# A change to a kernel

A Trainium2 kernel in raw Bass. Each change is traced through the code before it is run; then its result is given, and at the end why.

## The inputs

The reference program's inputs, by name, type and shape:

~~~text
r_user_dense: float32 [2048, 25]
r_user_id: int32 [2048]
r_item_id: int32 [2048]
r_item_category: int32 [2048]
r_item_dur_bkt: int32 [2048]
r_item_dense: float32 [2048, 3]
r_history_seq: int32 [2048, 200]
L0_rec_user_W: float32 [25000, 64]
L0_rec_item_W: float32 [62500, 64]
L0_rec_cat_W: float32 [1000, 16]
L0_rec_dur_W: float32 [20, 8]
L0_rec_hist_W: float32 [62501, 64]
L0_rec_aW0: float32 [256, 64]
L0_rec_ab0: float32 [64]
L0_rec_aW1: float32 [64, 32]
L0_rec_ab1: float32 [32]
L0_rec_aW2: float32 [32, 1]
L0_rec_ab2: float32 [1]
L0_rec_mW0: float32 [244, 256]
L0_rec_mb0: float32 [256]
L0_rec_mW1: float32 [256, 128]
L0_rec_mb1: float32 [128]
L0_rec_mW2: float32 [128, 1]
L0_rec_mb2: float32 [1]
~~~

## The kernel

This version passes the check below. Parts that the changes do not touch are left out, as marked.

~~~python
from contextlib import ExitStack
import concourse.bass as bass
from concourse import mybir
F32 = mybir.dt.float32
I32 = mybir.dt.int32
ALU = mybir.AluOpType
ACT = mybir.ActivationFunctionType
AX = mybir.AxisListType
P = 128
SLOTS = 8
PAIRS = SLOTS // 2
MASKED = -1.0e9
ABSENT = -3.0e9
TAKEN = -3.0e38
def build(nc, a, out):
    B, L = a["history"].shape
    LAST = a["hist_W"].shape[0] - 1
    D = a["hist_W"].shape[1]
    G = B // P
    MAXC = L // SLOTS
    DUMMY = 4
    NK = (G * MAXC + MAXC) * SLOTS
    NU, NI = a["user_W"].shape[0], a["item_W"].shape[0]
    NC_, DC = a["cat_W"].shape
    ND, DD = a["dur_W"].shape
    H1, H2 = a["aW1"].shape
    FU, FI = a["user_dense"].shape[1], a["item_dense"].shape[1]
    M0, M1 = a["mW1"].shape
    X_USER, X_ITEM, X_CAT = 0, D, 2 * D
    X_DUR = X_CAT + DC
    X_UD = X_DUR + DD
    X_ID = X_UD + FU
    X_POOL = X_ID + FI
    XW = X_POOL + D
    XB = XW - P
    N = PAIRS * P
    AW = D + 1
    assert B % P == 0 and L % SLOTS == 0 and 2 * D == P and 4 * H2 == P and M0 == 2 * P and M1 == P
    ctx = ExitStack()
    with ctx:
        def sb(name, shape, dt=F32):
            return ctx.enter_context(nc.sbuf_tensor(name, shape, dt))
        def psum(name, shape):
            return ctx.enter_context(nc.psum_tensor(name, shape, F32))
        def sem(name):
            return ctx.enter_context(nc.semaphore(name))
# ... lines 47 to 54 left out
        chunks_i2 = sb("chunks_i2", [G, 1], I32)
        chunks_f = sb("chunks_f", [G, 1])
        plan = sb("plan", [1, 64], I32)
        ident = sb("ident", [P, P])
        scan = sb("scan", [G, 2 * G + 1])
        key = sb("key", [P, L])
        key_wrap = sb("key_wrap", [P, L])
        key_neg = sb("key_neg", [P, L])
        top8 = sb("top8", [P, SLOTS])
        top8_row = sb("top8_row", [P, SLOTS])
        rows_all = sb("rows_all", [P, NK], I32)
        vals_all = sb("vals_all", [P, NK])
        keep_all = sb("keep_all", [P, NK])
        pen_all = sb("pen_all", [P, NK])
        pen_pad = sb("pen_pad", [P, L])
        n_real = sb("n_real", [P, 1])
        n_last = sb("n_last", [P, G + 1])
        has_last = sb("has_last", [P, 1])
        has_pen = sb("has_pen", [P, 1])
        last_kept = sb("last_kept", [P, 1])
        last_start = sb("last_start", [P, G + 1])
        last_score = sb("last_score", [P, G + 1])
        idx = [sb(f"idx{p}", [P, SLOTS], I32) for p in range(2)]
        hist_in = sb("hist_in", [P, 2, SLOTS, D])
        hist_pe = sb("hist_pe", [P, SLOTS * D])
        rows_x = sb("rows_x", [P, 2, SLOTS + 1, AW])
        hT = sb("hT", [P, N])
        pT = sb("pT", [P, N])
        h1 = sb("h1", [P, N])
        h2 = sb("h2", [P, N // 2])
        score9 = sb("score9", [P, SLOTS + 1])
        neg_max = sb("neg_max", [P, 1])
        e9 = sb("e9", [P, SLOTS + 1])
        prod = sb("prod", [P, SLOTS + 1, AW])
        inv_sum = sb("inv_sum", [P, 1])
        itemT = sb("itemT", [P, G * P])
        x_all = sb("x_all", [P, G + 1, XW])
# ... lines 92 to 109 left out
        b0 = sb("b0", [P, 1])
        b1 = sb("b1", [P, 1])
        b2 = sb("b2", [P, 1])
# ... lines 113 to 120 left out
        psT = psum("psT", [P, 512])
        psL1 = psum("psL1", [P, 512])
        psL2 = psum("psL2", [P, 512])
        psS = psum("psS", [P, 512])
# ... lines 125 to 140 left out
        plan_ready = sem("plan_ready")
        w_ready = sem("w_ready")
        sorted_ = sem("sorted_")
        sorting = sem("sorting")
        sort_step = sem("sort_step")
        prep_step = sem("prep_step")
        fin_step = sem("fin_step")
        soft_step = sem("soft_step")
# ... lines 149 to 151 left out
        landed = sem("landed")
        copied = sem("copied")
        transposed = sem("transposed")
        hT_ready = sem("hT_ready")
        pT_ready = sem("pT_ready")
        l1_done = sem("l1_done")
        h1_ready = sem("h1_ready")
        l2_done = sem("l2_done")
        h2_ready = sem("h2_ready")
        scored = sem("scored")
        scores_read = sem("scores_read")
        masked = sem("masked")
        weighted = sem("weighted")
        pooled = sem("pooled")
# ... lines 166 to 176 left out
        stored = sem("stored")
        def grouped(ap):
            return ap.rearrange("(p g) f -> p g f", g=G)
        def load_plan(eng, g):
            n = eng.value_load(plan[0:1, bass.ds(g, 1)], min_val=1, max_val=MAXC)
            before = eng.value_load(plan[0:1, bass.ds(g + 32, 1)], min_val=0, max_val=G * MAXC)
            return n, before
        block = ctx.enter_context(nc.Block())
        N_CONST, N_WEIGHT, N_DENSE = 2, 22, 2
        @block.sync
        def _(sp):
# ... lines 188 to 191 left out
            sp.dma_start(scan[:, :], a["scan"]).then_inc(consts_loaded, 16)
            sp.wait_ge(zeroed, 1)
            sp.dma_start(x_all[:, 1:G + 1, X_UD:X_UD + FU], grouped(a["user_dense"])).then_inc(dense_loaded, 16)
            sp.dma_start(x_all[:, 1:G + 1, X_ID:X_ID + FI], grouped(a["item_dense"])).then_inc(dense_loaded, 16)
            sp.wait_ge(plan_ready, 1)
            total = sp.value_load(plan[0:1, 32 + G:33 + G], min_val=G, max_val=G * MAXC)
            halves = sp.snap((total + 1) // 2)
            for p in range(2):
                sp.wait_ge(sorted_, p + 1)
                sp.dma_start(idx[p][:, :], rows_all[:, p * SLOTS:(p + 1) * SLOTS]).then_inc(idx_loaded[p], 16)
            with sp.Fori(0, halves) as i:
                for p in range(2):
                    sp.wait_ge(gathered[p], (i + 1) * (16 * SLOTS))
                    sp.sem_inc(landed, 1)
                    sp.wait_ge(sorted_, i * 2 + (3 + p))
                    sp.dma_start(idx[p][:, :], rows_all[:, bass.ds(i * (2 * SLOTS) + (2 + p) * SLOTS, SLOTS)]
                                 ).then_inc(idx_loaded[p], 16)
            last = sp.snap(halves * 16 + 16)
            for p in range(2):
                sp.wait_ge(idx_loaded[p], last)
            sp.wait_ge(probs_ready, 1)
            sp.dma_start(out.rearrange("(p g) -> p g", g=G), probs[:, :]).then_inc(stored, 16)
            sp.wait_ge(stored, 16)
        @block.gpsimd
        def _(pool):
            def rows(table, ids, dst):
                return pool.indirect_dma_start(
                    out=dst, out_offset=None, in_=table, in_offset=bass.IndirectOffsetOnAxis(ap=ids, axis=0))
# ... lines 220 to 223 left out
            for g in range(G):
                rows(a["user_W"], row_ids[:, 0, g:g + 1], x_all[:, g + 1, X_USER:X_USER + D]).then_inc(side_gathered, 16)
                rows(a["cat_W"], row_ids[:, 2, g:g + 1], x_all[:, g + 1, X_CAT:X_CAT + DC]).then_inc(side_gathered, 16)
                rows(a["dur_W"], row_ids[:, 3, g:g + 1], x_all[:, g + 1, X_DUR:X_DUR + DD]).then_inc(side_gathered, 16)
            pool.wait_ge(plan_ready, 1)
            total = pool.value_load(plan[0:1, 32 + G:33 + G], min_val=G, max_val=G * MAXC)
            with pool.Fori(0, pool.snap((total + 1) // 2)) as i:
                for p in range(2):
                    pool.wait_ge(idx_loaded[p], (i + 1) * 16)
                    pool.wait_ge(copied, i * 4 + (2 * p + 2))
                    pool.sem_inc(begun, 1)
                    for j in range(SLOTS):
# ... lines 236 to 240 left out
        def _(act):
# ... lines 242 to 245 left out
            def load(dst, src):
                act.dma_start(dst, src).then_inc(weights_loaded, 16)
                return 1
# ... lines 249 to 286 left out
            def mlp(slot, g1):
                act.wait_ge(dense_loaded, 16 * N_DENSE)
                act.wait_ge(x_ready, g1)
                act.activation(x_pe[:, :], x_all[:, slot, :] if isinstance(slot, int)
                               else x_all[:, bass.ds(slot, 1), :].rearrange("p o f -> p (o f)"),
                               ACT.Copy).then_inc(x_copied, 1)
                act.wait_ge(xT_done, g1)
                act.activation(xT[:, 0:P], psX[:, 0:P], ACT.Copy)
                act.activation(xT[0:XB, P:2 * P], psX[0:XB, P:2 * P], ACT.Copy).then_inc(xT_ready, 1)
                act.wait_ge(m0_done, g1)
                act.activation(m0[:, 0:P], psM0[:, 0:P], ACT.Relu, bias=mb0[:, 0:1])
                act.activation(m0[:, P:2 * P], psM0[:, P:2 * P], ACT.Relu, bias=mb0[:, 1:2]).then_inc(m0_ready, 1)
                act.wait_ge(m1_done, g1)
                act.activation(m1[:, :], psM1[:, 0:P], ACT.Relu, bias=mb1[:, :]).then_inc(m1_ready, 1)
                act.wait_ge(y_done, g1)
                dst = logits[:, slot:slot + 1] if isinstance(slot, int) else logits[:, bass.ds(slot, 1)]
                act.activation(dst, psY[:, 0:1], ACT.Copy).then_inc(y_read, 1)
            act.wait_ge(plan_ready, 1)
            act.wait_ge(side_gathered, 16 * 3 * G)
            with act.Fori(0, G) as g:
                chunks, before = load_plan(act, g)
                with act.Fori(0, chunks) as c:
                    t = act.snap(before + c)
                    half = act.snap(t % 2)
                    act.wait_ge(landed, t + 1)
                    act.wait_ge(transposed, t + 1)
                    src = hist_in[:, bass.ds(half, 1), :, :].rearrange("p o j d -> p (o j) d")
                    act.activation(hist_pe[:, :].rearrange("p (j d) -> p j d", d=D), src, ACT.Copy
                                   ).then_inc(copied, 1)
                    act.wait_ge(pooled, t + 1)
                    act.activation(rows_x[:, bass.ds(half, 1), 0:SLOTS, 0:D].rearrange("p o j d -> p (o j) d"),
                                   src, ACT.Copy).then_inc(copied, 1)
                    act.wait_ge(transposed, t + 2)
                    act.activation(hT[:, :], psT[:, :], ACT.Copy).then_inc(hT_ready, 1)
                    act.wait_ge(l1_done, t + 1)
                    act.activation(h1[:, :], psL1[:, :], ACT.Relu, bias=b0[:, :]).then_inc(h1_ready, 1)
                    act.wait_ge(l2_done, t + 1)
                    act.activation(h2[:, :], psL2[:, 0:N // 2], ACT.Relu, bias=b1[:, :]).then_inc(h2_ready, 1)
                    act.wait_ge(masked, t + 1)
                    act.activation(e9[:, :], score9[:, :], ACT.Exp, bias=neg_max[:, :]).then_inc(weighted, 1)
                mlp(g, g + 1)
            mlp(G, G + 1)
# ... lines 329 to 331 left out
        def _(pe):
# ... lines 333 to 342 left out
            for r in range(G // 4):
# ... lines 344 to 356 left out
                for q in range(4):
                    ins = pe.matmul(psS[:, 16 + 4 * r + q:17 + 4 * r + q], hl2[:, q * P:(q + 1) * P], w2[0:H2, 0:1],
                                    start=True, stop=True)
                ins.then_inc(setup_pe, 1)
            pe.wait_ge(w_ready, 1 + G // 4)
            pe.sem_inc(transposed, 1)
            def mlp(g1):
                pe.wait_ge(x_copied, g1)
                pe.transpose(psX[:, 0:P], x_pe[:, 0:P], ident[:, :])
                pe.transpose(psX[0:XB, P:2 * P], x_pe[:, P:XW], ident[:, :]).then_inc(xT_done, 1)
                pe.wait_ge(xT_ready, g1)
                for h in range(2):
                    pe.matmul(psM0[:, h * P:(h + 1) * P], mw0[:, 0, h * P:(h + 1) * P], xT[:, 0:P],
                              start=True, stop=False)
                    ins = pe.matmul(psM0[:, h * P:(h + 1) * P], mw0[0:XB, 1, h * P:(h + 1) * P], xT[0:XB, P:2 * P],
                                    start=False, stop=True)
                ins.then_inc(m0_done, 1)
                pe.wait_ge(m0_ready, g1)
                for h in range(2):
                    ins = pe.matmul(psM1[:, 0:P], mw1[:, h, :], m0[:, h * P:(h + 1) * P],
                                    start=(h == 0), stop=(h == 1))
                ins.then_inc(m1_done, 1)
                pe.wait_ge(m1_ready, g1)
                pe.matmul(psY[:, 0:1], m1[:, :], mw2[:, :], start=True, stop=True).then_inc(y_done, 1)
            pe.wait_ge(plan_ready, 1)
            with pe.Fori(0, G) as g:
                chunks, before = load_plan(pe, g)
                item = itemT[:, bass.ds(g * P, P)].rearrange("p (o n) -> p o n", o=1).broadcast_to([P, PAIRS, P])
                with pe.Fori(0, chunks) as c:
                    t = pe.snap(before + c)
                    pe.wait_ge(copied, t * 2 + 5)
                    for q in range(PAIRS):
                        ins = pe.transpose(psT[:, q * P:(q + 1) * P], hist_pe[:, q * P:(q + 1) * P], ident[:, :])
                    ins.then_inc(transposed, 1)
                    pe.matmul(psL1[:, :].rearrange("p (q n) -> p q n", q=PAIRS), w_item[:, :], item,
                              start=True, stop=False)
                    pe.wait_ge(hT_ready, t + 1)
                    pe.matmul(psL1[:, :], w_hist[:, :], hT[:, :], start=False, stop=False)
                    pe.wait_ge(pT_ready, t + 1)
                    pe.matmul(psL1[:, :], w_prod[:, :], pT[:, :], start=False, stop=True).then_inc(l1_done, 1)
                    pe.wait_ge(h1_ready, t + 1)
                    for u in range(2):
                        ins = pe.matmul(psL2[u * 2 * H2:(u + 1) * 2 * H2, 0:2 * P], w1[:, :],
                                        h1[:, u * 2 * P:(u + 1) * 2 * P], start=True, stop=True)
                    ins.then_inc(l2_done, 1)
                    pe.wait_ge(h2_ready, t + 1)
                    pe.wait_ge(scores_read, t + 1)
# ... lines 404 to 411 left out
        def _(dve):
            step = [0]
            def chain(ins):
                step[0] += 1
                ins.then_inc(setup_dve, 1)
                dve.wait_ge(setup_dve, step[0])
            dve.memset(x_all[:, :, :], 0.0)
# ... lines 419 to 422 left out
            dve.memset(vals_all[:, :], 0.0)
# ... lines 424 to 448 left out
            chain(dve.tensor_scalar(chunks_f[:, :], chunks_i2[:, :], 1.0, None, ALU.max))
            assert step[0] == 7
            dve.wait_ge(setup_pe, 2)
            chain(dve.tensor_copy(plan[:, 0:G], psX[0:1, P:P + G]))
            dve.tensor_copy(plan[:, 32:33 + G], psX[0:1, P + G:P + 2 * G + 1]).then_inc(plan_ready, 1)
            dve.wait_ge(plan_ready, 1)
            PREP = 10
            def prepare(g, n0):
                ids = hist_ids[:, bass.ds(g, 1), :].rearrange("p o l -> p (o l)")
                dve.wait_ge(prep_step, n0)
                dve.tensor_scalar(key_wrap[:, :], ids, 0.0, float(LAST + 1), ALU.is_lt, ALU.mult
                                  ).then_inc(prep_step, 1)
                dve.wait_ge(prep_step, n0 + 1)
                dve.scalar_tensor_tensor(out=key_neg[:, :], in0=ids, scalar=-1.0, in1=key_wrap[:, :],
                                         op0=ALU.mult, op1=ALU.subtract).then_inc(prep_step, 1)
                dve.wait_ge(prep_step, n0 + 2)
                dve.tensor_scalar(key_wrap[:, :], key_neg[:, :], float(LAST), float(LAST), ALU.add, ALU.min
                                  ).then_inc(prep_step, 1)
                dve.wait_ge(prep_step, n0 + 3)
                dve.scalar_tensor_tensor(out=key[:, :], in0=ids, scalar=0.0, in1=key_wrap[:, :],
                                         op0=ALU.is_equal, op1=ALU.add).then_inc(prep_step, 1)
                dve.wait_ge(prep_step, n0 + 4)
                dve.tensor_scalar(key_neg[:, :], key[:, :], 0.0, None, ALU.is_gt).then_inc(prep_step, 1)
                dve.wait_ge(prep_step, n0 + 5)
                dve.tensor_reduce(n_real[:, :], key_neg[:, :], AX.X, ALU.add).then_inc(prep_step, 1)
                dve.wait_ge(prep_step, n0 + 6)
                dve.tensor_scalar(n_last[:, bass.ds(g, 1)], n_real[:, :], -1.0, float(L), ALU.mult, ALU.add)
                dve.tensor_scalar(has_last[:, :], n_real[:, :], float(L), None, ALU.is_lt).then_inc(prep_step, 1)
                dve.wait_ge(prep_step, n0 + 7)
                dve.tensor_scalar(has_pen[:, :], has_last[:, :], -ABSENT, ABSENT, ALU.mult, ALU.add
                                  ).then_inc(prep_step, 1)
                dve.tensor_tensor(last_kept[:, :], last_score[:, bass.ds(g, 1)], has_last[:, :], ALU.mult
                                  ).then_inc(prep_step, 1)
                dve.wait_ge(prep_step, n0 + 9)
                dve.tensor_tensor(last_start[:, bass.ds(g, 1)], last_kept[:, :], has_pen[:, :], ALU.add
                                  ).then_inc(prep_step, 1)
            def sort(before, chunks, prepared):
                with dve.Fori(0, chunks) as c:
                    k = dve.snap(before + c)
                    dve.wait_ge(prep_step, prepared)
                    dve.wait_ge(sort_step, k * 4 + 4)
                    dve.sem_inc(sorting, 1)
                    flat = bass.ds(k * SLOTS, SLOTS)
                    dve.max(top8[:, :], key[:, :]).then_inc(sort_step, 1)
                    dve.wait_ge(sort_step, k * 4 + 5)
                    dve.tensor_scalar(top8_row[:, :], top8[:, :], -1.0, float(LAST), ALU.mult, ALU.add
                                      ).then_inc(sort_step, 1)
                    dve.tensor_scalar(vals_all[:, flat], top8[:, :], 1.0, None, ALU.mult).then_inc(sort_step, 1)
                    dve.match_replace(key[:, :], top8[:, :], key[:, :], TAKEN).then_inc(sort_step, 1)
                    dve.wait_ge(sort_step, k * 4 + 8)
                    dve.tensor_scalar(rows_all[:, flat], top8_row[:, :], 0.0, float(LAST), ALU.max, ALU.min
                                      ).then_inc(sorted_, 1)
            def masks(before, n0, k_end):
                span = bass.ds(before * SLOTS, L)
                dve.wait_ge(sorted_, k_end)
                dve.tensor_scalar(pen_all[:, span], vals_all[:, span], 0.0, ABSENT, ALU.is_le, ALU.mult
                                  ).then_inc(prep_step, 1)
                dve.tensor_scalar(pen_pad[:, :], vals_all[:, span], float(LAST), MASKED, ALU.is_gt, ALU.mult
                                  ).then_inc(prep_step, 1)
                dve.wait_ge(prep_step, n0 + 2)
                dve.tensor_tensor(pen_all[:, span], pen_all[:, span], pen_pad[:, :], ALU.add
                                  ).then_inc(prep_step, 1)
                dve.wait_ge(prep_step, n0 + 3)
                dve.tensor_scalar(keep_all[:, span], pen_all[:, span], 0.0, None, ALU.is_equal
                                  ).then_inc(prep_step, 1)
            dve.wait_ge(weights_loaded, 16 * (N_WEIGHT + 13))
            dve.tensor_tensor(w_hist[:, :], w_hist[:, :], w_diff[:, :], ALU.add)
# ... lines 516 to 519 left out
            for r in range(G // 4):
                dve.wait_ge(setup_act, 3 * r + 2)
                dve.tensor_copy(itemT[D:P, r * N:(r + 1) * N], psT[0:D, :]).then_inc(w_ready, 1)
            dve.wait_ge(setup_pe, 4 * (G // 4) + 3)
            chain(dve.tensor_scalar(last_score[:, 0:G], psS[:, 16:16 + G], b2[:, :], None, ALU.add))
            def load_next(g):
                n = dve.value_load(plan[0:1, bass.ds(g, 1)], min_val=1, max_val=MAXC)
                b = dve.value_load(plan[0:1, bass.ds(g + 32, 1)], min_val=0, max_val=G * MAXC)
                return n, b
            dve.sem_inc(sort_step, 4)
            with dve.Fori(0, 1) as z:
                n0_, b0_ = load_next(z)
                prepare(z, z * (PREP + 4) + 1)
                sort(b0_, n0_, z + PREP + 1)
                masks(b0_, z * (PREP + 4) + 1 + PREP, n0_ + b0_)
            dve.sem_inc(scores_read, 1)
            dve.sem_inc(pooled, 2)
            def finish(slot, half, n0):
                acc = rows_x[:, bass.ds(half, 1), SLOTS, :].rearrange("p o f -> p (o f)")
                dve.wait_ge(fin_step, n0)
                dve.reciprocal(inv_sum[:, :], acc[:, D:AW]).then_inc(fin_step, 1)
                dve.wait_ge(fin_step, n0 + 1)
                dst = x_all[:, slot, X_POOL:XW] if isinstance(slot, int) else \
                    x_all[:, bass.ds(slot, 1), X_POOL:XW].rearrange("p o f -> p (o f)")
                dve.tensor_scalar(dst, acc[:, 0:D], inv_sum[:, :], None, ALU.mult).then_inc(x_ready, 1)
                return acc
            dve.sem_inc(fin_step, 1)
            with dve.Fori(0, G) as g:
                chunks, before = load_plan(dve, g)
                start = dve.snap(before % 2)
                dve.wait_ge(pooled, before + 2)
                acc = finish(g, start, g * 3 + 1)
                dve.wait_ge(x_ready, g + 1)
                dve.tensor_scalar(acc, last_row[:, :], n_last[:, bass.ds(g, 1)], None, ALU.mult).then_inc(fin_step, 1)
                dve.tensor_scalar(score9[:, SLOTS:SLOTS + 1], last_start[:, bass.ds(g, 1)], 1.0, None, ALU.mult
                                  ).then_inc(fin_step, 1)
                n1, b1_ = load_next(g + 1)
                prepare(g + 1, (g + 1) * (PREP + 4) + 1)
                sort(b1_, n1, (g + 1) * (PREP + 4) + (1 + PREP))
                masks(b1_, (g + 1) * (PREP + 4) + (1 + PREP), n1 + b1_)
                with dve.Fori(0, chunks) as c:
                    t = dve.snap(before + c)
                    half = dve.snap(t % 2)
                    other = dve.compute_val(dve.snap((t + 1) % 2))
                    flat = bass.ds(t * SLOTS, SLOTS)
                    dve.wait_ge(hT_ready, t + 1)
                    item = itemT[:, bass.ds(g * P, P)].rearrange("p (o n) -> p o n", o=1).broadcast_to([P, PAIRS, P])
                    dve.tensor_tensor(pT[:, :].rearrange("p (q n) -> p q n", q=PAIRS),
                                      psT[:, :].rearrange("p (q n) -> p q n", q=PAIRS), item, ALU.mult
                                      ).then_inc(pT_ready, 1)
                    dve.wait_ge(scored, t + 1)
                    dve.wait_ge(fin_step, g * 3 + 4)
                    dve.scalar_tensor_tensor(out=score9[:, 0:SLOTS], in0=psS[:, 0:SLOTS], scalar=b2[:, :],
                                             in1=keep_all[:, flat], op0=ALU.add, op1=ALU.mult
                                             ).then_inc(scores_read, 1)
                    dve.wait_ge(scores_read, t + 2)
                    dve.tensor_tensor(score9[:, 0:SLOTS], score9[:, 0:SLOTS], pen_all[:, flat], ALU.add
                                      ).then_inc(soft_step, 1)
                    dve.wait_ge(soft_step, t * 3 + 1)
                    dve.tensor_reduce(neg_max[:, :], score9[:, :], AX.X, ALU.max, negate=True).then_inc(masked, 1)
                    dve.wait_ge(weighted, t + 1)
                    dve.tensor_scalar(score9[:, SLOTS:SLOTS + 1], neg_max[:, :], -1.0, None, ALU.mult
                                      ).then_inc(soft_step, 1)
                    dve.wait_ge(copied, t * 2 + 6)
                    dve.tensor_tensor(prod[:, :, :],
                                      rows_x[:, bass.ds(half, 1), :, :].rearrange("p o j f -> p (o j) f"),
                                      e9[:, :].rearrange("p (j o) -> p j o", o=1).broadcast_to([P, SLOTS + 1, AW]),
                                      ALU.mult).then_inc(soft_step, 1)
                    dve.wait_ge(soft_step, t * 3 + 3)
                    dve.tensor_reduce(rows_x[:, bass.ds(other, 1), SLOTS, :].rearrange("p o f -> p (o f)"),
                                      prod[:, :, :].rearrange("p j f -> p f j"), AX.X, ALU.add).then_inc(pooled, 1)
                    dve.wait_ge(pooled, t + 3)
            with dve.Fori(0, 1) as z:
                total = dve.value_load(plan[0:1, bass.ds(z + (32 + G), 1)], min_val=G, max_val=G * MAXC)
                finish(G, dve.snap(total % 2), z + (G * 3 + 1))
_NAMES = {
# ... lines 596 to 601 left out
def kernel(**inputs):
# ... lines 603 to 611 left out
    args = {k: nc.dram_tensor(f"in_{k}", v.shape, mybir.dt.from_np(v.dtype), kind="ExternalInput").ap()
            for k, v in arrays.items()}
    out = nc.dram_tensor("out_y", [arrays["history"].shape[0]], F32, kind="ExternalOutput").ap()
# ... lines 615 to 618 left out
~~~

## The check

Each version is built for the chip and then run in the instruction-level simulator with its race detector on. The run must end, and the outputs must be finite and agree with the reference within bounds. A version can fail by a data race, a semaphore race, a deadlock, NaN or inf, wrong values, a read of memory that it has not written, or a refusal by the build. The simulator fills memory that was never written with NaN and refuses most reads of bytes that still belong to an earlier tile.

## Change 1, to the kernel above

~~~diff
--- before.py
+++ after.py
@@ -11,13 +11,15 @@
 PAIRS = SLOTS // 2
 MASKED = -1.0e9
 ABSENT = -3.0e9
-TAKEN = -3.0e38
+MIN_CHUNKS = 2
+PAD_KEY = 0.25
 def build(nc, a, out):
     B, L = a["history"].shape
     LAST = a["hist_W"].shape[0] - 1
     D = a["hist_W"].shape[1]
     G = B // P
     MAXC = L // SLOTS
+    LAST_KEY = -(LAST + 1.0)
     DUMMY = 4
     NK = (G * MAXC + MAXC) * SLOTS
     NU, NI = a["user_W"].shape[0], a["item_W"].shape[0]
@@ -59,15 +61,13 @@
         scan = sb("scan", [G, 2 * G + 1])
         key = sb("key", [P, L])
         key_wrap = sb("key_wrap", [P, L])
-        key_neg = sb("key_neg", [P, L])
+        key_row = sb("key_row", [P, L])
         top8 = sb("top8", [P, SLOTS])
-        top8_row = sb("top8_row", [P, SLOTS])
         rows_all = sb("rows_all", [P, NK], I32)
         vals_all = sb("vals_all", [P, NK])
         keep_all = sb("keep_all", [P, NK])
         pen_all = sb("pen_all", [P, NK])
         pen_pad = sb("pen_pad", [P, L])
-        n_real = sb("n_real", [P, 1])
         n_last = sb("n_last", [P, G + 1])
         has_last = sb("has_last", [P, 1])
         has_pen = sb("has_pen", [P, 1])
@@ -142,7 +142,7 @@
         w_ready = sem("w_ready")
         sorted_ = sem("sorted_")
         sorting = sem("sorting")
-        sort_step = sem("sort_step")
+        sort_chain = sem("sort_chain")
         prep_step = sem("prep_step")
         fin_step = sem("fin_step")
         soft_step = sem("soft_step")
@@ -178,7 +178,7 @@
         def grouped(ap):
             return ap.rearrange("(p g) f -> p g f", g=G)
         def load_plan(eng, g):
-            n = eng.value_load(plan[0:1, bass.ds(g, 1)], min_val=1, max_val=MAXC)
+            n = eng.value_load(plan[0:1, bass.ds(g, 1)], min_val=MIN_CHUNKS, max_val=MAXC)
             before = eng.value_load(plan[0:1, bass.ds(g + 32, 1)], min_val=0, max_val=G * MAXC)
             return n, before
         block = ctx.enter_context(nc.Block())
@@ -194,7 +194,7 @@
             sp.dma_start(x_all[:, 1:G + 1, X_UD:X_UD + FU], grouped(a["user_dense"])).then_inc(dense_loaded, 16)
             sp.dma_start(x_all[:, 1:G + 1, X_ID:X_ID + FI], grouped(a["item_dense"])).then_inc(dense_loaded, 16)
             sp.wait_ge(plan_ready, 1)
-            total = sp.value_load(plan[0:1, 32 + G:33 + G], min_val=G, max_val=G * MAXC)
+            total = sp.value_load(plan[0:1, 32 + G:33 + G], min_val=G * MIN_CHUNKS, max_val=G * MAXC)
             halves = sp.snap((total + 1) // 2)
             for p in range(2):
                 sp.wait_ge(sorted_, p + 1)
@@ -206,6 +206,7 @@
                     sp.wait_ge(sorted_, i * 2 + (3 + p))
                     sp.dma_start(idx[p][:, :], rows_all[:, bass.ds(i * (2 * SLOTS) + (2 + p) * SLOTS, SLOTS)]
                                  ).then_inc(idx_loaded[p], 16)
+            sp.sem_inc(landed, 1)
             last = sp.snap(halves * 16 + 16)
             for p in range(2):
                 sp.wait_ge(idx_loaded[p], last)
@@ -226,7 +227,7 @@
                 rows(a["cat_W"], row_ids[:, 2, g:g + 1], x_all[:, g + 1, X_CAT:X_CAT + DC]).then_inc(side_gathered, 16)
                 rows(a["dur_W"], row_ids[:, 3, g:g + 1], x_all[:, g + 1, X_DUR:X_DUR + DD]).then_inc(side_gathered, 16)
             pool.wait_ge(plan_ready, 1)
-            total = pool.value_load(plan[0:1, 32 + G:33 + G], min_val=G, max_val=G * MAXC)
+            total = pool.value_load(plan[0:1, 32 + G:33 + G], min_val=G * MIN_CHUNKS, max_val=G * MAXC)
             with pool.Fori(0, pool.snap((total + 1) // 2)) as i:
                 for p in range(2):
                     pool.wait_ge(idx_loaded[p], (i + 1) * 16)
@@ -301,27 +302,40 @@
                 act.wait_ge(y_done, g1)
                 dst = logits[:, slot:slot + 1] if isinstance(slot, int) else logits[:, bass.ds(slot, 1)]
                 act.activation(dst, psY[:, 0:1], ACT.Copy).then_inc(y_read, 1)
-            act.wait_ge(plan_ready, 1)
+            act.sem_inc(weighted, 1)
             act.wait_ge(side_gathered, 16 * 3 * G)
+            def rows_of(half):
+                if isinstance(half, int):
+                    return hist_in[:, half, :, :], rows_x[:, half, 0:SLOTS, 0:D]
+                return (hist_in[:, bass.ds(half, 1), :, :].rearrange("p o j d -> p (o j) d"),
+                        rows_x[:, bass.ds(half, 1), 0:SLOTS, 0:D].rearrange("p o j d -> p (o j) d"))
+            def copy_hist(half):
+                act.activation(hist_pe[:, :].rearrange("p (j d) -> p j d", d=D), rows_of(half)[0], ACT.Copy
+                               ).then_inc(copied, 1)
+            def copy_rows(half):
+                src, dst = rows_of(half)
+                act.activation(dst, src, ACT.Copy).then_inc(copied, 1)
+            act.wait_ge(landed, 1)
+            copy_hist(0)
+            copy_rows(0)
+            act.wait_ge(transposed, 1)
+            act.activation(hT[:, :], psT[:, :], ACT.Copy).then_inc(hT_ready, 1)
             with act.Fori(0, G) as g:
                 chunks, before = load_plan(act, g)
                 with act.Fori(0, chunks) as c:
                     t = act.snap(before + c)
-                    half = act.snap(t % 2)
-                    act.wait_ge(landed, t + 1)
+                    other = act.snap((t + 1) % 2)
+                    act.wait_ge(landed, t + 2)
                     act.wait_ge(transposed, t + 1)
-                    src = hist_in[:, bass.ds(half, 1), :, :].rearrange("p o j d -> p (o j) d")
-                    act.activation(hist_pe[:, :].rearrange("p (j d) -> p j d", d=D), src, ACT.Copy
-                                   ).then_inc(copied, 1)
-                    act.wait_ge(pooled, t + 1)
-                    act.activation(rows_x[:, bass.ds(half, 1), 0:SLOTS, 0:D].rearrange("p o j d -> p (o j) d"),
-                                   src, ACT.Copy).then_inc(copied, 1)
+                    copy_hist(other)
+                    act.wait_ge(l1_done, t + 1)
+                    act.activation(h1[:, :], psL1[:, :], ACT.Relu, bias=b0[:, :]).then_inc(h1_ready, 1)
                     act.wait_ge(transposed, t + 2)
                     act.activation(hT[:, :], psT[:, :], ACT.Copy).then_inc(hT_ready, 1)
-                    act.wait_ge(l1_done, t + 1)
-                    act.activation(h1[:, :], psL1[:, :], ACT.Relu, bias=b0[:, :]).then_inc(h1_ready, 1)
                     act.wait_ge(l2_done, t + 1)
                     act.activation(h2[:, :], psL2[:, 0:N // 2], ACT.Relu, bias=b1[:, :]).then_inc(h2_ready, 1)
+                    act.wait_ge(pooled, t + 2)
+                    copy_rows(other)
                     act.wait_ge(masked, t + 1)
                     act.activation(e9[:, :], score9[:, :], ACT.Exp, bias=neg_max[:, :]).then_inc(weighted, 1)
                 mlp(g, g + 1)
@@ -359,7 +373,10 @@
                                     start=True, stop=True)
                 ins.then_inc(setup_pe, 1)
             pe.wait_ge(w_ready, 1 + G // 4)
-            pe.sem_inc(transposed, 1)
+            def transpose_rows():
+                for q in range(PAIRS):
+                    ins = pe.transpose(psT[:, q * P:(q + 1) * P], hist_pe[:, q * P:(q + 1) * P], ident[:, :])
+                ins.then_inc(transposed, 1)
             def mlp(g1):
                 pe.wait_ge(x_copied, g1)
                 pe.transpose(psX[:, 0:P], x_pe[:, 0:P], ident[:, :])
@@ -379,21 +396,21 @@
                 pe.wait_ge(m1_ready, g1)
                 pe.matmul(psY[:, 0:1], m1[:, :], mw2[:, :], start=True, stop=True).then_inc(y_done, 1)
             pe.wait_ge(plan_ready, 1)
+            pe.wait_ge(copied, 5)
+            transpose_rows()
             with pe.Fori(0, G) as g:
                 chunks, before = load_plan(pe, g)
                 item = itemT[:, bass.ds(g * P, P)].rearrange("p (o n) -> p o n", o=1).broadcast_to([P, PAIRS, P])
                 with pe.Fori(0, chunks) as c:
                     t = pe.snap(before + c)
-                    pe.wait_ge(copied, t * 2 + 5)
-                    for q in range(PAIRS):
-                        ins = pe.transpose(psT[:, q * P:(q + 1) * P], hist_pe[:, q * P:(q + 1) * P], ident[:, :])
-                    ins.then_inc(transposed, 1)
                     pe.matmul(psL1[:, :].rearrange("p (q n) -> p q n", q=PAIRS), w_item[:, :], item,
                               start=True, stop=False)
                     pe.wait_ge(hT_ready, t + 1)
                     pe.matmul(psL1[:, :], w_hist[:, :], hT[:, :], start=False, stop=False)
                     pe.wait_ge(pT_ready, t + 1)
                     pe.matmul(psL1[:, :], w_prod[:, :], pT[:, :], start=False, stop=True).then_inc(l1_done, 1)
+                    pe.wait_ge(copied, t * 2 + 7)
+                    transpose_rows()
                     pe.wait_ge(h1_ready, t + 1)
                     for u in range(2):
                         ins = pe.matmul(psL2[u * 2 * H2:(u + 1) * 2 * H2, 0:2 * P], w1[:, :],
@@ -415,12 +432,14 @@
                 step[0] += 1
                 ins.then_inc(setup_dve, 1)
                 dve.wait_ge(setup_dve, step[0])
-            dve.memset(x_all[:, :, :], 0.0)
+            dve.memset(x_all[:, 0, :], 0.0)
+            dve.memset(e9[:, :], 1.0)
+            dve.memset(neg_max[:, :], 0.0)
             dve.memset(rows_x[:, :, :, :], 1.0)
             for w in (w_hist, w_diff, w_prod, w1, w2):
                 dve.memset(w[:, :], 0.0)
             dve.memset(last_row[:, D:AW], 1.0)
-            dve.memset(vals_all[:, :], 0.0)
+            dve.memset(vals_all[:, :], LAST_KEY)
             dve.memset(hist_ids[:, G, :], LAST)
             dve.memset(logits[:, :], 0.0)
             dve.memset(plan[:, :], DUMMY)
@@ -446,64 +465,50 @@
             chain(dve.tensor_scalar(chunks_i[:, :], max_col[:, :], float(SLOTS - 1), None, ALU.add))
             chain(dve.tensor_scalar(chunks_i2[:, :], chunks_i[:, :], SLOTS.bit_length() - 1, None,
                                     ALU.logical_shift_right))
-            chain(dve.tensor_scalar(chunks_f[:, :], chunks_i2[:, :], 1.0, None, ALU.max))
+            chain(dve.tensor_scalar(chunks_f[:, :], chunks_i2[:, :], float(MIN_CHUNKS), None, ALU.max))
             assert step[0] == 7
             dve.wait_ge(setup_pe, 2)
             chain(dve.tensor_copy(plan[:, 0:G], psX[0:1, P:P + G]))
             dve.tensor_copy(plan[:, 32:33 + G], psX[0:1, P + G:P + 2 * G + 1]).then_inc(plan_ready, 1)
             dve.wait_ge(plan_ready, 1)
-            PREP = 10
+            PREP = 8
             def prepare(g, n0):
                 ids = hist_ids[:, bass.ds(g, 1), :].rearrange("p o l -> p (o l)")
                 dve.wait_ge(prep_step, n0)
                 dve.tensor_scalar(key_wrap[:, :], ids, 0.0, float(LAST + 1), ALU.is_lt, ALU.mult
                                   ).then_inc(prep_step, 1)
                 dve.wait_ge(prep_step, n0 + 1)
-                dve.scalar_tensor_tensor(out=key_neg[:, :], in0=ids, scalar=-1.0, in1=key_wrap[:, :],
-                                         op0=ALU.mult, op1=ALU.subtract).then_inc(prep_step, 1)
+                dve.tensor_tensor(key_row[:, :], ids, key_wrap[:, :], ALU.add).then_inc(prep_step, 1)
                 dve.wait_ge(prep_step, n0 + 2)
-                dve.tensor_scalar(key_wrap[:, :], key_neg[:, :], float(LAST), float(LAST), ALU.add, ALU.min
+                dve.tensor_scalar(key_wrap[:, :], key_row[:, :], 0.0, float(LAST), ALU.max, ALU.min
                                   ).then_inc(prep_step, 1)
                 dve.wait_ge(prep_step, n0 + 3)
-                dve.scalar_tensor_tensor(out=key[:, :], in0=ids, scalar=0.0, in1=key_wrap[:, :],
-                                         op0=ALU.is_equal, op1=ALU.add).then_inc(prep_step, 1)
-                dve.wait_ge(prep_step, n0 + 4)
-                dve.tensor_scalar(key_neg[:, :], key[:, :], 0.0, None, ALU.is_gt).then_inc(prep_step, 1)
+                dve.tensor_scalar(key_row[:, :], key_wrap[:, :], -1.0, -1.0, ALU.mult, ALU.add
+                                  ).then_inc(prep_step, 1)
+                dve.tensor_scalar(pen_pad[:, :], ids, 0.0, PAD_KEY, ALU.is_equal, ALU.mult
+                                  ).then_inc(prep_step, 1)
                 dve.wait_ge(prep_step, n0 + 5)
-                dve.tensor_reduce(n_real[:, :], key_neg[:, :], AX.X, ALU.add).then_inc(prep_step, 1)
+                dve.tensor_tensor(key[:, :], key_row[:, :], pen_pad[:, :], ALU.add).then_inc(prep_step, 1)
                 dve.wait_ge(prep_step, n0 + 6)
-                dve.tensor_scalar(n_last[:, bass.ds(g, 1)], n_real[:, :], -1.0, float(L), ALU.mult, ALU.add)
-                dve.tensor_scalar(has_last[:, :], n_real[:, :], float(L), None, ALU.is_lt).then_inc(prep_step, 1)
+                dve.tensor_scalar(key_row[:, :], key[:, :], LAST_KEY, None, ALU.is_le).then_inc(prep_step, 1)
                 dve.wait_ge(prep_step, n0 + 7)
-                dve.tensor_scalar(has_pen[:, :], has_last[:, :], -ABSENT, ABSENT, ALU.mult, ALU.add
-                                  ).then_inc(prep_step, 1)
-                dve.tensor_tensor(last_kept[:, :], last_score[:, bass.ds(g, 1)], has_last[:, :], ALU.mult
-                                  ).then_inc(prep_step, 1)
-                dve.wait_ge(prep_step, n0 + 9)
-                dve.tensor_tensor(last_start[:, bass.ds(g, 1)], last_kept[:, :], has_pen[:, :], ALU.add
-                                  ).then_inc(prep_step, 1)
-            def sort(before, chunks, prepared):
-                with dve.Fori(0, chunks) as c:
-                    k = dve.snap(before + c)
-                    dve.wait_ge(prep_step, prepared)
-                    dve.wait_ge(sort_step, k * 4 + 4)
-                    dve.sem_inc(sorting, 1)
-                    flat = bass.ds(k * SLOTS, SLOTS)
-                    dve.max(top8[:, :], key[:, :]).then_inc(sort_step, 1)
-                    dve.wait_ge(sort_step, k * 4 + 5)
-                    dve.tensor_scalar(top8_row[:, :], top8[:, :], -1.0, float(LAST), ALU.mult, ALU.add
-                                      ).then_inc(sort_step, 1)
-                    dve.tensor_scalar(vals_all[:, flat], top8[:, :], 1.0, None, ALU.mult).then_inc(sort_step, 1)
-                    dve.match_replace(key[:, :], top8[:, :], key[:, :], TAKEN).then_inc(sort_step, 1)
-                    dve.wait_ge(sort_step, k * 4 + 8)
-                    dve.tensor_scalar(rows_all[:, flat], top8_row[:, :], 0.0, float(LAST), ALU.max, ALU.min
-                                      ).then_inc(sorted_, 1)
+                dve.tensor_reduce(n_last[:, bass.ds(g, 1)], key_row[:, :], AX.X, ALU.add).then_inc(prep_step, 1)
+            def sort_step(k):
+                flat = bass.ds(k * SLOTS, SLOTS)
+                dve.max(top8[:, :], key[:, :]).then_inc(sort_chain, 1)
+                dve.wait_ge(sort_chain, k * 3 + 1)
+                dve.tensor_scalar(rows_all[:, flat], top8[:, :], -1.0, -1.0, ALU.mult, ALU.add
+                                  ).then_inc(sorted_, 1)
+                dve.tensor_scalar(vals_all[:, flat], top8[:, :], 1.0, None, ALU.mult).then_inc(sort_chain, 1)
+                dve.match_replace(key[:, :], top8[:, :], key[:, :], LAST_KEY).then_inc(sort_chain, 1)
+                dve.wait_ge(sort_chain, k * 3 + 3)
+                dve.sem_inc(sorting, 1)
             def masks(before, n0, k_end):
                 span = bass.ds(before * SLOTS, L)
-                dve.wait_ge(sorted_, k_end)
-                dve.tensor_scalar(pen_all[:, span], vals_all[:, span], 0.0, ABSENT, ALU.is_le, ALU.mult
-                                  ).then_inc(prep_step, 1)
-                dve.tensor_scalar(pen_pad[:, :], vals_all[:, span], float(LAST), MASKED, ALU.is_gt, ALU.mult
+                dve.wait_ge(sort_chain, k_end * 3)
+                dve.tensor_scalar(pen_all[:, span], vals_all[:, span], LAST_KEY, ABSENT, ALU.is_le, ALU.mult
+                                  ).then_inc(prep_step, 1)
+                dve.tensor_scalar(pen_pad[:, :], vals_all[:, span], PAD_KEY / 2 - 1, MASKED, ALU.is_gt, ALU.mult
                                   ).then_inc(prep_step, 1)
                 dve.wait_ge(prep_step, n0 + 2)
                 dve.tensor_tensor(pen_all[:, span], pen_all[:, span], pen_pad[:, :], ALU.add
@@ -511,6 +516,27 @@
                 dve.wait_ge(prep_step, n0 + 3)
                 dve.tensor_scalar(keep_all[:, span], pen_all[:, span], 0.0, None, ALU.is_equal
                                   ).then_inc(prep_step, 1)
+            START = 4
+            def start_score(g, n0):
+                n = n_last[:, bass.ds(g, 1)]
+                dve.tensor_scalar(has_last[:, :], n, 0.0, None, ALU.is_gt).then_inc(prep_step, 1)
+                dve.wait_ge(prep_step, n0 + 1)
+                dve.tensor_scalar(has_pen[:, :], has_last[:, :], -ABSENT, ABSENT, ALU.mult, ALU.add
+                                  ).then_inc(prep_step, 1)
+                dve.tensor_tensor(last_kept[:, :], last_score[:, bass.ds(g, 1)], has_last[:, :], ALU.mult
+                                  ).then_inc(prep_step, 1)
+                dve.wait_ge(prep_step, n0 + 3)
+                dve.tensor_tensor(last_start[:, bass.ds(g, 1)], last_kept[:, :], has_pen[:, :], ALU.add
+                                  ).then_inc(prep_step, 1)
+            PER_GROUP, FIRST = PREP + 4 + START, 1
+            with dve.Fori(0, 1) as z:
+                n_first, k_first = load_plan(dve, z)
+                prepare(z, z + FIRST)
+                dve.wait_ge(prep_step, z + (FIRST + PREP))
+                dve.sem_inc(sorting, 1)
+                with dve.Fori(0, n_first) as c:
+                    sort_step(k_first + c)
+                masks(k_first, z + (FIRST + PREP), k_first + n_first)
             dve.wait_ge(weights_loaded, 16 * (N_WEIGHT + 13))
             dve.tensor_tensor(w_hist[:, :], w_hist[:, :], w_diff[:, :], ALU.add)
             dve.tensor_scalar(w_item[D:P, :], w_item[D:P, :], -1.0, None, ALU.mult)
@@ -522,76 +548,87 @@
                 dve.tensor_copy(itemT[D:P, r * N:(r + 1) * N], psT[0:D, :]).then_inc(w_ready, 1)
             dve.wait_ge(setup_pe, 4 * (G // 4) + 3)
             chain(dve.tensor_scalar(last_score[:, 0:G], psS[:, 16:16 + G], b2[:, :], None, ALU.add))
-            def load_next(g):
-                n = dve.value_load(plan[0:1, bass.ds(g, 1)], min_val=1, max_val=MAXC)
-                b = dve.value_load(plan[0:1, bass.ds(g + 32, 1)], min_val=0, max_val=G * MAXC)
-                return n, b
-            dve.sem_inc(sort_step, 4)
             with dve.Fori(0, 1) as z:
-                n0_, b0_ = load_next(z)
-                prepare(z, z * (PREP + 4) + 1)
-                sort(b0_, n0_, z + PREP + 1)
-                masks(b0_, z * (PREP + 4) + 1 + PREP, n0_ + b0_)
+                start_score(z, z + (FIRST + PREP + 4))
             dve.sem_inc(scores_read, 1)
-            dve.sem_inc(pooled, 2)
-            def finish(slot, half, n0):
+            dve.sem_inc(pooled, 1)
+            def times_item(g, t):
+                item = itemT[:, bass.ds(g * P, P)].rearrange("p (o n) -> p o n", o=1).broadcast_to([P, PAIRS, P])
+                dve.wait_ge(hT_ready, t + 1)
+                dve.tensor_tensor(pT[:, :].rearrange("p (q n) -> p q n", q=PAIRS),
+                                  psT[:, :].rearrange("p (q n) -> p q n", q=PAIRS), item, ALU.mult
+                                  ).then_inc(pT_ready, 1)
+            def sum_before(t, half, other):
+                dve.wait_ge(weighted, t + 1)
+                dve.wait_ge(copied, t * 2 + 4)
+                dve.wait_ge(pooled, t + 1)
+                dve.tensor_tensor(prod[:, :, :],
+                                  rows_x[:, bass.ds(other, 1), :, :].rearrange("p o j f -> p (o j) f"),
+                                  e9[:, :].rearrange("p (j o) -> p j o", o=1).broadcast_to([P, SLOTS + 1, AW]),
+                                  ALU.mult).then_inc(soft_step, 1)
+                dve.wait_ge(soft_step, t * 3 + 1)
+                dve.tensor_reduce(rows_x[:, bass.ds(half, 1), SLOTS, :].rearrange("p o f -> p (o f)"),
+                                  prod[:, :, :].rearrange("p j f -> p f j"), AX.X, ALU.add).then_inc(pooled, 1)
+            def softmax(t):
+                flat = bass.ds(t * SLOTS, SLOTS)
+                dve.wait_ge(scored, t + 1)
+                dve.scalar_tensor_tensor(out=score9[:, 0:SLOTS], in0=psS[:, 0:SLOTS], scalar=b2[:, :],
+                                         in1=keep_all[:, flat], op0=ALU.add, op1=ALU.mult
+                                         ).then_inc(scores_read, 1)
+                dve.wait_ge(scores_read, t + 2)
+                dve.tensor_tensor(score9[:, 0:SLOTS], score9[:, 0:SLOTS], pen_all[:, flat], ALU.add
+                                  ).then_inc(soft_step, 1)
+                dve.wait_ge(soft_step, t * 3 + 3)
+                dve.tensor_reduce(neg_max[:, :], score9[:, :], AX.X, ALU.max, negate=True).then_inc(masked, 1)
+            def finish(slot, half, t, n0):
                 acc = rows_x[:, bass.ds(half, 1), SLOTS, :].rearrange("p o f -> p (o f)")
-                dve.wait_ge(fin_step, n0)
+                dve.wait_ge(pooled, t + 2)
                 dve.reciprocal(inv_sum[:, :], acc[:, D:AW]).then_inc(fin_step, 1)
                 dve.wait_ge(fin_step, n0 + 1)
                 dst = x_all[:, slot, X_POOL:XW] if isinstance(slot, int) else \
                     x_all[:, bass.ds(slot, 1), X_POOL:XW].rearrange("p o f -> p (o f)")
                 dve.tensor_scalar(dst, acc[:, 0:D], inv_sum[:, :], None, ALU.mult).then_inc(x_ready, 1)
                 return acc
-            dve.sem_inc(fin_step, 1)
             with dve.Fori(0, G) as g:
                 chunks, before = load_plan(dve, g)
-                start = dve.snap(before % 2)
-                dve.wait_ge(pooled, before + 2)
-                acc = finish(g, start, g * 3 + 1)
+                next_chunks = dve.value_load(plan[0:1, bass.ds(g + 1, 1)], min_val=1, max_val=MAXC)
+                next_before = dve.value_load(plan[0:1, bass.ds(g + 33, 1)], min_val=0, max_val=G * MAXC)
+                steps = (g + 1) * PER_GROUP + FIRST
+                times_item(g, before)
+                start = dve.compute_val(dve.snap(before % 2))
+                sum_before(before, start, dve.compute_val(dve.snap((before + 1) % 2)))
+                acc = finish(g, start, before, g * 2)
+                dve.tensor_scalar(score9[:, SLOTS:SLOTS + 1], last_start[:, bass.ds(g, 1)], 1.0, None, ALU.mult
+                                  ).then_inc(soft_step, 1)
                 dve.wait_ge(x_ready, g + 1)
                 dve.tensor_scalar(acc, last_row[:, :], n_last[:, bass.ds(g, 1)], None, ALU.mult).then_inc(fin_step, 1)
-                dve.tensor_scalar(score9[:, SLOTS:SLOTS + 1], last_start[:, bass.ds(g, 1)], 1.0, None, ALU.mult
-                                  ).then_inc(fin_step, 1)
-                n1, b1_ = load_next(g + 1)
-                prepare(g + 1, (g + 1) * (PREP + 4) + 1)
-                sort(b1_, n1, (g + 1) * (PREP + 4) + (1 + PREP))
-                masks(b1_, (g + 1) * (PREP + 4) + (1 + PREP), n1 + b1_)
-                with dve.Fori(0, chunks) as c:
+                prepare(g + 1, steps)
+                dve.wait_ge(fin_step, g * 2 + 2)
+                dve.wait_ge(prep_step, steps + PREP)
+                dve.sem_inc(sorting, 1)
+                sort_step(next_before + 0)
+                softmax(before)
+                with dve.Fori(1, chunks) as c:
                     t = dve.snap(before + c)
-                    half = dve.snap(t % 2)
+                    half = dve.compute_val(dve.snap(t % 2))
                     other = dve.compute_val(dve.snap((t + 1) % 2))
-                    flat = bass.ds(t * SLOTS, SLOTS)
-                    dve.wait_ge(hT_ready, t + 1)
-                    item = itemT[:, bass.ds(g * P, P)].rearrange("p (o n) -> p o n", o=1).broadcast_to([P, PAIRS, P])
-                    dve.tensor_tensor(pT[:, :].rearrange("p (q n) -> p q n", q=PAIRS),
-                                      psT[:, :].rearrange("p (q n) -> p q n", q=PAIRS), item, ALU.mult
-                                      ).then_inc(pT_ready, 1)
-                    dve.wait_ge(scored, t + 1)
-                    dve.wait_ge(fin_step, g * 3 + 4)
-                    dve.scalar_tensor_tensor(out=score9[:, 0:SLOTS], in0=psS[:, 0:SLOTS], scalar=b2[:, :],
-                                             in1=keep_all[:, flat], op0=ALU.add, op1=ALU.mult
-                                             ).then_inc(scores_read, 1)
-                    dve.wait_ge(scores_read, t + 2)
-                    dve.tensor_tensor(score9[:, 0:SLOTS], score9[:, 0:SLOTS], pen_all[:, flat], ALU.add
-                                      ).then_inc(soft_step, 1)
-                    dve.wait_ge(soft_step, t * 3 + 1)
-                    dve.tensor_reduce(neg_max[:, :], score9[:, :], AX.X, ALU.max, negate=True).then_inc(masked, 1)
-                    dve.wait_ge(weighted, t + 1)
+                    times_item(g, t)
+                    sum_before(t, half, other)
                     dve.tensor_scalar(score9[:, SLOTS:SLOTS + 1], neg_max[:, :], -1.0, None, ALU.mult
                                       ).then_inc(soft_step, 1)
-                    dve.wait_ge(copied, t * 2 + 6)
-                    dve.tensor_tensor(prod[:, :, :],
-                                      rows_x[:, bass.ds(half, 1), :, :].rearrange("p o j f -> p (o j) f"),
-                                      e9[:, :].rearrange("p (j o) -> p j o", o=1).broadcast_to([P, SLOTS + 1, AW]),
-                                      ALU.mult).then_inc(soft_step, 1)
-                    dve.wait_ge(soft_step, t * 3 + 3)
-                    dve.tensor_reduce(rows_x[:, bass.ds(other, 1), SLOTS, :].rearrange("p o f -> p (o f)"),
-                                      prod[:, :, :].rearrange("p j f -> p f j"), AX.X, ALU.add).then_inc(pooled, 1)
-                    dve.wait_ge(pooled, t + 3)
+                    with dve.If(c < next_chunks):
+                        sort_step(next_before + c)
+                    softmax(t)
+                with dve.If(chunks < next_chunks):
+                    with dve.Fori(chunks, next_chunks) as c:
+                        sort_step(next_before + c)
+                masks(next_before, steps + PREP, next_before + next_chunks)
+                start_score(g + 1, steps + PREP + 4)
             with dve.Fori(0, 1) as z:
-                total = dve.value_load(plan[0:1, bass.ds(z + (32 + G), 1)], min_val=G, max_val=G * MAXC)
-                finish(G, dve.snap(total % 2), z + (G * 3 + 1))
+                total = dve.value_load(plan[0:1, bass.ds(z + (32 + G), 1)], min_val=G * MIN_CHUNKS, max_val=G * MAXC)
+                half = dve.compute_val(dve.snap(total % 2))
+                sum_before(total, half, dve.compute_val(dve.snap((total + 1) % 2)))
+                finish(G, half, total, z + G * 2)
 _NAMES = {
     "user_dense": "r_user_dense", "user_id": "r_user_id", "item_id": "r_item_id",
     "item_category": "r_item_category", "item_dur_bkt": "r_item_dur_bkt", "item_dense": "r_item_dense",
~~~

### Trace

1. The hunks, in order.
 - Constants: `MIN_CHUNKS`, `PAD_KEY`, `LAST_KEY`. Buffers: `key_row` for `key_neg`; `top8_row` and `n_real` go. `sort_chain` replaces `sort_step`.
 - `load_plan` and all three total loads: new minima. SP: one extra `landed`.
 - ACT: `plan_ready` wait removed, `weighted` seeded, chunk 0 copies before the loop, copies for t+1 inside it.
 - PE: chunk 0 transposed before the loop, chunk t+1 between layers 1 and 2.
 - DVE setup: `x_all` memset narrowed to slot 0; `e9` and `neg_max` set; `vals_all` starts at `LAST_KEY`.
 - DVE: new key encoding, `sort_step`, `masks`, `start_score`; first sort moved up; pooling one chunk late; `finish` and the interleaved sort rewritten.

2. Keys. Row r gives -r-1, so row LAST gives exactly `LAST_KEY`. Id 0 gives -0.75, and its row is 0.75-1 = -0.25, which becomes integer 0 by truncation or rounding. A negative id wraps before the clamp; one wrapping to row 0 gives -1, below the pad threshold -0.875. `key_row` then counts keys <= `LAST_KEY`, the LAST entries. Taken keys become `LAST_KEY`, read as row LAST and masked `ABSENT`. Indices stay legal without the old clamp.

3. `prep_step`. `prepare` increments 1+1+1+2+1+1+1 = 8 = PREP. Its waits +1, +2, +3, +5, +6, +7 match. `masks` adds 4 and `start_score` adds 4, so PER_GROUP is 16: group 0 runs 1 to 17, group 1 starts at (0+1)*16+1 = 17. The seed of 1 is not printed. The first `prepare` now precedes the weight setup; whether the seed comes before that point lies in left-out lines.

4. `sort_chain`. Step k increments three times and waits 3k+1, then 3k+3. `masks` waits k_end*3. The `rows_all` write reads `top8` and signals only `sorted_`; does the next `max` overwrite `top8` too early? The later `match_replace` is waited for at 3k+3, and the Trainium skill calls the VectorE queue strict FIFO, with a held start after earlier operations. The `top8` read precedes an operation already complete.

5. `copied`. The old PE wait 2t+5 after the first copy of t gives a base of 4. The prologue makes 5 and 6. Trip t makes 2t+7 (history) and 2t+8 (rows). PE waits 5, then 2t+7. `sum_before(t)` needs rows t-1, complete at 2t+4: at t=0 the base, at t=1 value 6. The gather of chunk t waits 2t+2, the row copy of t-2.

6. Does ACT lose ordering on `plan`? `landed >= 1` follows SP's wait on `plan_ready`, so plan reads are ordered. The same chain puts the `rows_x` memset before `copy_rows(0)`, since `plan_ready` comes from a later VectorE operation. `copy_hist(0)` no longer waits for PE's setup token. Any setup use of `hist_pe` would be in left-out lines; `hT` and `psT` remain guarded by `transposed >= 1` and `w_ready`.

7. PE overlap. `transpose_rows` for t+1 writes `psT` after PE waited `hT_ready` t+1 and `pT_ready` t+1, so both readers are done, with no bank collision. ACT overwrites `hT` after `l1_done` t+1 and `transposed` t+2. `times_item(t+1)` waits `hT_ready` t+2, later than `l1_done` t+1, so `pT` is free. `hist_pe` for t+1 is written after `transposed` t+1, the transposes of t. `psL1` is rewritten only after `h1_ready` t+1.

8. Pooling. The seeds are `pooled`=1 and `weighted`=1. At t=0 `sum_before` reads `rows_x` half 1 (ones) and `e9` (ones), writing nines into half 0 slot 8; `finish` divides 9 by 9, finite. `acc` then becomes last_row*n_last in half 0. At t=1 other=0: the rows of chunk 0 and that accumulator are weighted by `e9` of chunk 0 and reduced into half 1. `score9[8]` becomes the old maximum, matching the accumulator's scale. At t=total the last chunk is folded in, `pooled` reaches total+2, and `finish` reads it. ACT's row copy waits `pooled` t+2, after the multiply read that half; it never touches slot 8 or column D.

9. `soft_step`. Each chunk adds product, `score9[8]` and penalty: 3t+1, 3t+2, 3t+3. The first and last group trips also follow this, because the group head replaces the `neg_max` write with the `last_start` write. `fin_step` goes 2g+1, 2g+2; the last `finish` waits 2G+1. `score9` is overwritten only after `weighted` t+1, the previous Exp.

10. Does the interleaved sort starve the gathers? Chunk s lands only after SP has seen `sorted_` >= s+2. Softmax t needs ACT past `landed` t+2, hence `sorted_` >= t+3. At t=before+c, c+1 next-group chunks are sorted if there are that many: before+chunks+c+1 >= before+c+3 since chunks >= 2. If the next group is shorter, the count is at least before+chunks+2, and c <= chunks-1 gives need <= before+chunks+2. At the group head `times_item` needs t+2 sorted, covered by the group's own two chunks. With chunks=2 and next=4, trips sort 0 and 1, and the tail sorts 2 and 3. The dummy group has 4, while SP needs at most total+3.

11. Last trip on ACT waits `landed` total+1. For total=16 SP's loop gives 16 and the extra increment 17. For total=17 it gives 18, then 19. The even case copies an already landed older half of `hist_in`; no gather follows, and the result is never scored.

12. `x_all` slots 1..G are no longer zeroed. User, category, duration and dense columns are written by printed DMAs, and `X_POOL` by `finish` 1..G. The item columns must come from left-out lines 220 to 223. Slot 0 is memset whole.

13. Bounds. The `masks` span ends at G*MAXC*8+L = NK. k reaches G*MAXC+MAXC-1, also within NK. `vals_all` beyond sorted chunks is memset, and a later `masks` covers only from `next_before`, sparing the current group. `key_row` replaces an equal buffer, so space does not grow.
   `last_start` is written at the end of one iteration and read after the waits of `sum_before` and `finish` on later VectorE results. `sorting` now counts one more per group, and no printed line waits on it.

14. Weighing. No printed line gives a fault. The riskiest access is the early `psT` overwrite by `transpose_rows` for t+1, closed by `pe.wait_ge(pT_ready, t + 1)` following `hT_ready`. The riskiest progress condition is closed by the minimum of two chunks. Doubt remains over the `prep_step` seed, the item columns and any setup use of `hist_pe`, all unseen. The forecast is a pass.

Verdict before the run: it passes the check (chance of passing: 77 in 100).

### Result

The version passed the check.

## Why change 1 passed

A near version failed with a data race:

~~~text
RaceCondition: Single-core race (core 0)
WRITE(rows_x) without proper synchronization with prior op READ(rows_x) which is DVE instruction #95, but this WRITE is only synchronized with DVE instructions through #94.
Prior Instruction I-1038 : DVE TensorTensor out=[dt.float32@prod_set:[[585, 128], [1, 585]]] in=[dt.float32@rows_x_set:R[DVE_tmp_1043][[1170, 128], [1, 585]], dt.float32@e9_set:[[9, 128], [1, 9], [0, 65]]] op=AluOpType.mult  update:S[soft_step]++1
[cut]
~~~

From that version to this one:

~~~diff
--- before.py
+++ after.py
@@ -552,5 +552,5 @@
                 start_score(z, z + (FIRST + PREP + 4))
             dve.sem_inc(scores_read, 1)
-            dve.sem_inc(pooled, 2)
+            dve.sem_inc(pooled, 1)
             def times_item(g, t):
                 item = itemT[:, bass.ds(g * P, P)].rearrange("p (o n) -> p o n", o=1).broadcast_to([P, PAIRS, P])
@@ -583,5 +583,5 @@
             def finish(slot, half, t, n0):
                 acc = rows_x[:, bass.ds(half, 1), SLOTS, :].rearrange("p o f -> p (o f)")
-                dve.wait_ge(pooled, t + 3)
+                dve.wait_ge(pooled, t + 2)
                 dve.reciprocal(inv_sum[:, :], acc[:, D:AW]).then_inc(fin_step, 1)
                 dve.wait_ge(fin_step, n0 + 1)
~~~

The easiest place to break is the reuse of a `rows_x` half. In trip t, `sum_before` multiplies rows t-1 out of `other`, which is (t+1)%2, while ACT's `copy_rows(other)` writes rows t+1 into that same half. Only ACT's `act.wait_ge(pooled, t + 2)` holds the write back. With `dve.sem_inc(pooled, 1)`, the count is t+1 before the sum of trip t and t+2 after its reduce. That reduce waits on `soft_step` 3t+1, the multiply's own completion.

The near version seeded 2. The sum of trip t-1 then already gave t+2, so ACT's wait was met one sum early; in trip 0 the seed met it. Its message names the DVE TensorTensor reading `rows_x` into `prod` as instruction #95, with the write synchronized only through #94. It does not print the writer; ACT's row copy is the likely one. The near `finish` waited t+3, the same event as t+2 under seed 1, so that line moves only to match the seed; left at t+3, it would wait for a sum not yet issued (not run).

The rule comes from the code's counts and the message: a write into a reused buffer that another engine read last must wait for an increment made after that read is complete. The pass settles nothing about the chip.

The trace in hindsight. The deciding step was 8: "ACT's row copy waits `pooled` t+2, after the multiply read that half", with the seed counted as 1. That is the real cause, though step 14 ranks `psT` as the riskiest access, while the near run failed on `rows_x`.

Step 4 is false in "with a held start after earlier operations". The Trainium skill, on VectorE, holds an instruction when start quadrants change or after certain pointer scalars; the `sort_step` operands all start at partition 0 and use no pointer scalar. FIFO order and the checker's pass remain.

Steps 3, 6 and 12 left the `prep_step` seed, any setup use of `hist_pe` and the item columns to left-out lines. The pass settles these for the simulator's check only.

To carry over. When a copy into a double buffer is moved ahead of the consumer, recount the consumer's semaphore from its seed and check that the copy's wait value is first reached after the last read of that half. A seed too high by one opens the write one step early.
